# Second layer norm of batch pairs 1 and 2 around the sixth and seventh steps: statistics, engine choice, and the place of finish and store

A Trainium2 kernel in Tile, reviewed for correctness before it was run.

## The reference

~~~python
import numpy as np
import jax
import jax.numpy as jnp
def _softmax(x, axis=-1):
    return jax.nn.softmax(x, axis=axis)
def _gelu(x):
    return jax.nn.gelu(x, approximate=True)
def _silu(x):
    return jax.nn.silu(x)
def _sigmoid(x):
    return jax.nn.sigmoid(x)
def _layernorm(x, axis=-1, eps=1e-05):
    m = jnp.mean(x, axis=axis, keepdims=True)
    v = jnp.var(x, axis=axis, keepdims=True)
    return (x - m) / jnp.sqrt(v + eps)
def _scatter_add(tgt, idx, src, axis=0):
    return tgt.at[idx].add(src)
def _segment_sum(src, seg, n):
    return jax.ops.segment_sum(src, seg, n)
kernel_name = 'mk_xattn_seq_d1_seqx_r4_28c815'
def setup_inputs(seed: int=0):
    np.random.seed(seed)
    _w = jnp.asarray
    def _rec_inputs():
        import jax
        import jax.numpy as jnp
        _rk = jax.random.key(seed)
        x = -0.0002928 + 1 * jax.random.normal(jax.random.fold_in(_rk, 1), (128, 128, 256), jnp.float32)
        _lenS = 128 - jax.random.randint(jax.random.fold_in(_rk, 7), (128,), 0, max(1, 128 // 4) + 1, jnp.int32)
        _lenS2 = 128 - jax.random.randint(jax.random.fold_in(_rk, 8), (128,), 0, max(1, 128 // 4) + 1, jnp.int32)
        _ctx_1024P = jax.random.normal(jax.random.fold_in(_rk, 11), (128, 16, 256), jnp.float32)
        _ctx_1024c = jax.random.dirichlet(jax.random.fold_in(_rk, 511), 0.3 * jnp.ones((16,), jnp.float32), (128, 128))
        _ctx_1024t = jnp.einsum('bsk,bkd->bsd', _ctx_1024c, _ctx_1024P)
        _ctx_1024t = _ctx_1024t * jax.lax.rsqrt(jnp.mean(jnp.square(_ctx_1024t)) + 1e-12) * 0.953939
        ctx_1024 = -1.39393e-06 + 0.999914 * (_ctx_1024t + 0.3 * jax.random.normal(jax.random.fold_in(_rk, 611), (128, 128, 256), jnp.float32))
        return (x, ctx_1024)
    x, ctx_1024 = _rec_inputs()
    def _L0_xattn_setup():
        import jax, jax.numpy as jnp
        import numpy as np
        D_MODEL = 256
        N_HEADS = 16
        D_K = D_MODEL // N_HEADS
        D_FF = 1024
        B, S = (2, 512)
        LN_EPS = 1e-05
        NEG_INF = -1e+30
        def layer_norm(x, g, b):
            mu = jnp.mean(x, axis=-1, keepdims=True)
            var = jnp.mean(jnp.square(x - mu), axis=-1, keepdims=True)
            return (x - mu) * jax.lax.rsqrt(var + LN_EPS) * g + b
        key = jax.random.key(seed)
        ks = jax.random.split(key, 16)
        sd = 0.02
        inp = {'query': jax.random.normal(ks[0], (B, S, D_MODEL), jnp.float32), 'key': jax.random.normal(ks[1], (B, S, D_MODEL), jnp.float32), 'values': jax.random.normal(ks[2], (B, S, D_MODEL), jnp.float32), 'Wq': jax.random.normal(ks[3], (D_MODEL, D_MODEL), jnp.float32) * sd, 'bq': jnp.zeros((D_MODEL,), jnp.float32), 'Wk': jax.random.normal(ks[4], (D_MODEL, D_MODEL), jnp.float32) * sd, 'bk': jnp.zeros((D_MODEL,), jnp.float32), 'Wv': jax.random.normal(ks[5], (D_MODEL, D_MODEL), jnp.float32) * sd, 'bv': jnp.zeros((D_MODEL,), jnp.float32), 'Wo': jax.random.normal(ks[6], (D_MODEL, D_MODEL), jnp.float32) * sd, 'bo': jnp.zeros((D_MODEL,), jnp.float32), 'ln1_g': jnp.ones((D_MODEL,), jnp.float32), 'ln1_b': jnp.zeros((D_MODEL,), jnp.float32), 'W1': jax.random.normal(ks[7], (D_MODEL, D_FF), jnp.float32) * sd, 'b1': jnp.zeros((D_FF,), jnp.float32), 'W2': jax.random.normal(ks[8], (D_FF, D_MODEL), jnp.float32) * sd, 'b2': jnp.zeros((D_MODEL,), jnp.float32), 'ln2_g': jnp.ones((D_MODEL,), jnp.float32), 'ln2_b': jnp.zeros((D_MODEL,), jnp.float32), 'mask': 0}
        return inp
    _L0_xattn_all = _L0_xattn_setup()
    _L0_xattn_in = {k: v for k, v in _L0_xattn_all.items() if k in ('Wq', 'bq', 'Wk', 'bk', 'Wv', 'bv', 'Wo', 'bo', 'ln1_g', 'ln1_b', 'W1', 'b1', 'W2', 'b2', 'ln2_g', 'ln2_b')}
    del _L0_xattn_all
    return {'x': x, 'ctx_1024': ctx_1024, 'L0_xattn_Wq': _L0_xattn_in['Wq'], 'L0_xattn_bq': _L0_xattn_in['bq'], 'L0_xattn_Wk': _L0_xattn_in['Wk'], 'L0_xattn_bk': _L0_xattn_in['bk'], 'L0_xattn_Wv': _L0_xattn_in['Wv'], 'L0_xattn_bv': _L0_xattn_in['bv'], 'L0_xattn_Wo': _L0_xattn_in['Wo'], 'L0_xattn_bo': _L0_xattn_in['bo'], 'L0_xattn_ln1_g': _L0_xattn_in['ln1_g'], 'L0_xattn_ln1_b': _L0_xattn_in['ln1_b'], 'L0_xattn_W1': _L0_xattn_in['W1'], 'L0_xattn_b1': _L0_xattn_in['b1'], 'L0_xattn_W2': _L0_xattn_in['W2'], 'L0_xattn_b2': _L0_xattn_in['b2'], 'L0_xattn_ln2_g': _L0_xattn_in['ln2_g'], 'L0_xattn_ln2_b': _L0_xattn_in['ln2_b']}
def reference(x, ctx_1024, L0_xattn_Wq, L0_xattn_bq, L0_xattn_Wk, L0_xattn_bk, L0_xattn_Wv, L0_xattn_bv, L0_xattn_Wo, L0_xattn_bo, L0_xattn_ln1_g, L0_xattn_ln1_b, L0_xattn_W1, L0_xattn_b1, L0_xattn_W2, L0_xattn_b2, L0_xattn_ln2_g, L0_xattn_ln2_b):
    import jax
    import jax.numpy as jnp
    def _L0_xattn_ref(query, key, values, Wq, bq, Wk, bk, Wv, bv, Wo, bo, ln1_g, ln1_b, W1, b1, W2, b2, ln2_g, ln2_b, mask):
        import jax, jax.numpy as jnp
        import numpy as np
        D_MODEL = 256
        N_HEADS = 16
        D_K = D_MODEL // N_HEADS
        D_FF = 1024
        B, S = (2, 512)
        LN_EPS = 1e-05
        NEG_INF = -1e+30
        def layer_norm(x, g, b):
            mu = jnp.mean(x, axis=-1, keepdims=True)
            var = jnp.mean(jnp.square(x - mu), axis=-1, keepdims=True)
            return (x - mu) * jax.lax.rsqrt(var + LN_EPS) * g + b
        b, s, d = query.shape
        q = (query @ Wq + bq).reshape(b, s, N_HEADS, D_K).transpose(0, 2, 1, 3)
        k = (key @ Wk + bk).reshape(b, s, N_HEADS, D_K).transpose(0, 2, 1, 3)
        v = (values @ Wv + bv).reshape(b, s, N_HEADS, D_K).transpose(0, 2, 1, 3)
        scores = jnp.einsum('bhqd,bhkd->bhqk', q, k) / jnp.sqrt(jnp.float32(D_K))
        i = jnp.arange(s)[:, None]
        j = jnp.arange(s)[None, :]
        allowed = j < i + mask
        scores = jnp.where(allowed, scores, NEG_INF)
        attn = jax.nn.softmax(scores, axis=-1)
        if mask == 0:
            attn = attn.at[:, :, 0, :].set(0.0)
        ctx = jnp.einsum('bhqk,bhkd->bhqd', attn, v)
        ctx = ctx.transpose(0, 2, 1, 3).reshape(b, s, d)
        attn_out = ctx @ Wo + bo
        x = layer_norm(query + attn_out, ln1_g, ln1_b)
        ffn = jax.nn.relu(x @ W1 + b1) @ W2 + b2
        out = layer_norm(x + ffn, ln2_g, ln2_b)
        return out
    x = _L0_xattn_ref(x, ctx_1024, ctx_1024, L0_xattn_Wq, L0_xattn_bq, L0_xattn_Wk, L0_xattn_bk, L0_xattn_Wv, L0_xattn_bv, L0_xattn_Wo, L0_xattn_bo, L0_xattn_ln1_g, L0_xattn_ln1_b, L0_xattn_W1, L0_xattn_b1, L0_xattn_W2, L0_xattn_b2, L0_xattn_ln2_g, L0_xattn_ln2_b, 0)
    return x
_drawn_inputs = setup_inputs
def setup_inputs(seed=0):
    import zlib
    import numpy as np
    out = dict(_drawn_inputs(seed))
    spreads = {'L0_xattn_bq': (0.0, 0.8),
     'L0_xattn_bk': (0.0, 0.8),
     'L0_xattn_bv': (0.0, 0.1),
     'L0_xattn_bo': (0.0, 0.1),
     'L0_xattn_ln1_g': (1.0, 0.2),
     'L0_xattn_ln1_b': (0.0, 0.1),
     'L0_xattn_b1': (0.0, 0.1),
     'L0_xattn_b2': (0.0, 0.1),
     'L0_xattn_ln2_g': (1.0, 0.2),
     'L0_xattn_ln2_b': (0.0, 0.1)}
    factors = {'L0_xattn_Wq': 8.0, 'L0_xattn_Wk': 8.0}
    for name, (base, spread) in spreads.items():
        noise = np.random.default_rng([zlib.crc32(name.encode()), seed]).standard_normal(out[name].shape)
        drawn = base * np.exp(spread * noise) if base else spread * noise
        out[name] = jnp.asarray(drawn.astype(out[name].dtype))
    for name, factor in factors.items():
        out[name] = (out[name] * factor).astype(out[name].dtype)
    return out
~~~

## The kernel before

This version passed the check below.

Parts that the change does not touch are left out, as marked.

~~~python
from contextlib import ExitStack
import concourse.bass as bass
import concourse.tile as tile
from concourse import mybir
from concourse.masks import make_identity
from concourse._compat import with_exitstack
F32 = mybir.dt.float32
AF = mybir.ActivationFunctionType
ALU = mybir.AluOpType
AX = mybir.AxisListType
P = 128
NEG_INF = -1e30
LN_EPS = 1e-5
@with_exitstack
def tile_cross_attention_block(
    ctx: ExitStack,
    tc: tile.TileContext,
    x: bass.AP,
    c: bass.AP,
    Wq: bass.AP,
    Wk: bass.AP,
    Wv: bass.AP,
# ... lines 23 to 36 left out
):
    nc = tc.nc
    B, S, D = x.shape
    assert S == P
    DFF = W1.shape[1]
    H = 16
    DK = D // H
    KC = D // P
    FC = DFF // P
    TP = 2 * P
    NS = P // 32
    HH = H // 2
    NP = B // 2
    HP = P // 2
    QSCALE = 1.0 / DK ** 0.5
    ET = mybir.EngineType
# ... lines 53 to 55 left out
    const = ctx.enter_context(tc.tile_pool(name="const", bufs=1))
    loads = ctx.enter_context(tc.tile_pool(name="loads", bufs=3))
    proj = ctx.enter_context(tc.tile_pool(name="proj", bufs=2))
    soft = ctx.enter_context(tc.tile_pool(name="soft", bufs=1))
    ffn = ctx.enter_context(tc.tile_pool(name="ffn", bufs=2))
    small = ctx.enter_context(tc.tile_pool(name="small", bufs=2))
    dram = ctx.enter_context(
        tc.tile_pool(name="dram", bufs=2, space=bass.MemoryType.DRAM)
    )
    psum = ctx.enter_context(tc.tile_pool(name="psum", bufs=1, space=bass.MemoryType.PSUM))
    states = {}
    blocks_of, tokens_of = {}, {}
    def load(ps, both="xc"):
        n = len(ps)
        for which in both:
            src = x if which == "x" else c
            t = loads.tile(
# ... lines 73 to 82 left out
    def load_tokens(g, us=slice(0, 4)):
        if g not in tokens_of:
            tokens_of[g] = loads.tile([P, 4, D], F32, tag="x", name=f"x_{g}", bufs=2)
# ... lines 86 to 88 left out
    def weight(w, name):
        n = w.shape[0] // P
        t = const.tile([P, n, w.shape[1]], F32, tag=name, name=name)
        nc.sync.dma_start(t, w.rearrange("(k p) n -> p k n", p=P))
        return t
    def column(v, name):
        t = const.tile([P, v.shape[1]], F32, tag=name, name=name)
        nc.scalar.dma_start(t, v)
        return t
    def chunks(v, name):
        t = const.tile([P, KC], F32, tag=name, name=name)
        nc.scalar.dma_start(t, v.rearrange("o (k p) -> p (o k)", p=P))
        return t
    def row(v, name):
        t = const.tile([P, v.shape[1]], F32, tag=name, name=name)
# ... lines 104 to 108 left out
    c_first = loads.tile([P, 4, D], F32, tag="cb2", name="c_first", bufs=2)
# ... lines 110 to 115 left out
    power = const.tile([P, 2, 1], F32, tag="power", name="power")
    nc.gpsimd.memset(power, -0.5)
    ident = const.tile([P, P], F32, tag="ident", name="ident")
    make_identity(nc, ident)
    table = const.tile([P, 2, 1], F32, tag="table", name="table")
# ... lines 121 to 137 left out
    be1b_r = const.tile([P, D], F32, tag="be1b_r", name="be1b_r")
    neg = const.tile([P, 2, HP], F32, tag="neg", name="neg")
# ... lines 140 to 145 left out
    one = const.tile([1, P], F32, tag="one", name="one")
    nc.gpsimd.memset(one, 1.0)
    half4 = const.tile([P, 2, NS], F32, tag="half4", name="half4")
    half = const.tile([P, 2], F32, tag="half", name="half")
# ... lines 150 to 161 left out
    for i in range(2):
        vz = const.tile([P, 2, HH, 4, DK], F32, tag=f"vz{i}", name=f"vz{i}")
        nc.gpsimd.memset(vz, 0.0)
        vzs.append(vz)
        vd = const.tile([P, 2, HH, 2, DK], F32, tag=f"vd{i}", name=f"vd{i}")
        nc.gpsimd.memset(vd, 0.0)
        vds.append(vd)
    cxT = const.tile([P, KC, 2, P], F32, tag="cxT", name="cxT")
    nc.gpsimd.memset(cxT, 0.0)
    bov_r = const.tile([P, D], F32, tag="bov_r", name="bov_r")
    turns = [0]
    def at_bank(i, name):
        return psum.tile([P, 512], F32, tag=f"b{i}", name=name)
# ... lines 175 to 189 left out
    def across(dst, src, name, queue):
        n = src.shape[2]
        mid = dram.tile([NS, NS, 32, n], F32, tag=name[: name.index("_")], name=name)
# ... lines 193 to 197 left out
    def tokens(p, which):
        st = states.setdefault(p, {})
        st[which + "T"] = proj.tile([P, KC, TP], F32, tag=which + "T", name=f"{which}T_{p}")
# ... lines 201 to 203 left out
    def add_bo(p):
        st = states[p]
        st["xb"] = proj.tile([P, 2, D], F32, tag="xb", name=f"xb_{p}")
# ... lines 207 to 217 left out
    def queries(p):
        st = states[p]
        st["qT"] = proj.tile([P, KC, TP], F32, tag="qT", name=f"qT_{p}")
# ... lines 221 to 229 left out
    def project_keys(p):
        st = states[p]
        st["kT"] = proj.tile([P, KC, 2, TP], F32, tag="kT", name=f"kT_{p}")
# ... lines 233 to 271 left out
    def wide(name):
        return soft.tile([P, NS * (H + HH) * 32], F32, tag="wide", name=name, bufs=4)
    def room(p, hi):
# ... lines 275 to 280 left out
        st["nmx", hi] = small.tile([P, H], F32, tag=f"nmx{hi}", name=f"nmx{hi}_{p}")
# ... lines 282 to 347 left out
    ALL, ONE, TWO = slice(0, H), slice(0, HH), slice(HH, H)
    def sums(p, hi, part):
# ... lines 350 to 352 left out
        rs = small.tile([P, H], F32, tag=f"rs{hi}", name=f"rs{hi}_{p}_{part.start}")
        if ("su", hi) in st:
            su, rs = st["su", hi][:, part], rs[:, part]
        else:
            su = small.tile([P, H], F32, tag=f"su{hi}", name=f"su{hi}_{p}_{part.start}")
# ... lines 358 to 360 left out
        nc.gpsimd.tensor_tensor(
            sm[:, part, :], sm[:, part, :],
            rs[:, :, None].to_broadcast([P, part.stop - part.start, n]), ALU.mult,
        )
    def turn(p, hi, t):
# ... lines 366 to 371 left out
            st["sm", hi].rearrange("p h j -> p (h j)")[:, t * 1024 : (t + 1) * 1024].rearrange(
                "p (n j a) -> p n j a", j=NS, a=32
            ),
        )
    def bring(p, queue, which):
        st = states[p]
        if "pT" not in st:
            pT = st["pT whole"] = wide(f"pT_{p}").rearrange("p (i n) -> p i n", i=NS)
            st["pT"] = pT.rearrange("p i (n a) -> p i n a", a=32)
        for u in which:
            i, j = u // NS, u % NS
            queue.dma_start(
                st["pT whole"][32 * j : 32 * j + 32, i, :], st["tb"][32 * i : 32 * i + 32, j, :]
            )
    def turn_on_pe(p, hi, ts):
        st = states[p]
        sm = st["sm", hi].rearrange("p h j -> p (h j)")
        if "pT" not in st:
            pT = wide(f"pT_{p}").rearrange("p (i n) -> p i n", i=NS)
            st["pT"] = pT.rearrange("p i (n a) -> p i n a", a=32)
        for t in ts:
            pt = bank(f"ptp{hi}_{p}_{t}")
            for i in range(4):
                at = (4 * t + i) * P
                nc.tensor.transpose(pt[:, i * P : (i + 1) * P], sm[:, at : at + P], ident)
            n = 4 * t if hi else H + 4 * t
            nc.scalar.copy(
                st["pT"][:, :, n : n + 4, :].rearrange("p i n a -> p n i a"),
                pt.rearrange("p (n i a) -> p n i a", i=NS, a=32),
            )
    def weigh(p):
        st = states[p]
        pT = st.pop("pT")
        pc = at_bank(7, f"pc_{p}") if p > 1 else bank(f"pc_{p}")
        for m in range(KC):
            for s in range(2):
                at = (m * 2 + s) * P
                for j in range(NS):
                    nc.tensor.matmul(
                        pc[32 * j : 32 * j + 32, at : at + HP],
                        st["vd"][:, s, 4 * m + j].rearrange("p e d -> p (e d)"),
                        pT[:, 2 * s : 2 * s + 2, H + 2 * j + m, :],
                        start=True, stop=True,
                    )
            for s in range(2):
                at = (m * 2 + s) * P
                for e in range(2):
                    for j in range(NS):
                        nc.tensor.matmul(
                            pc[32 * j : 32 * j + 32, at + HP : at + P],
                            st["vz"][:, s, 4 * m + j, 2 * e : 2 * e + 2, :].rearrange(
                                "p e d -> p (e d)"
                            ),
                            pT[:, 2 * s : 2 * s + 2, 4 * j + 2 * m + e, :],
                            start=(e == 0), stop=(e == 1),
                        )
        st["pc"] = pc
    def context(p):
        pc = states[p].pop("pc").rearrange("p (u i) -> p u i", i=P)
        nc.scalar.copy(cxT.rearrange("p m s i -> p (m s) i")[:, :, 1:], pc[:, :, 1:])
    def attention_out(p):
        st = states[p]
        po = st["po"] = at_bank(5, f"po_{p}") if p > 1 else bank(f"po_{p}")
        for s in range(2):
            for k in range(KC):
                nc.tensor.matmul(
                    po[:, s * D : (s + 1) * D], cxT[:, k, s, :], wo[:, k, :],
                    start=(k == 0), stop=(k == KC - 1),
                )
    def stats(p, t, i):
        st = states[p]
        mv = st["mv", i] = small.tile([P, 2, 2], F32, tag=f"mv{i}", name=f"mv{i}_{p}")
        for s in range(2):
            bs = small.tile([P, 6], F32, tag="bs", name=f"bs{i}_{p}_{s}", bufs=4)
            nc.vector.bn_stats(bs, t[:, s])
            nc.vector.bn_aggr(mv[:, s], bs)
    def deviation(p, i):
        st = states[p]
        ve = small.tile([P, 2, 1], F32, tag=f"ve{i}", name=f"ve{i}_{p}")
        sd = st["sd", i] = small.tile([P, 2, 1], F32, tag=f"sd{i}", name=f"sd{i}_{p}")
        nc.gpsimd.tensor_scalar(ve, st["mv", i][:, :, 1:2], LN_EPS, None, ALU.add)
        nc.gpsimd.tensor_tensor(sd, ve, power, ALU.pow)
    def attention_sum(p):
        st = states[p]
        t1 = st["t1"] = ffn.tile([P, 2, D], F32, tag="t1", name=f"t1_{p}")
        nc.vector.tensor_tensor(
            t1, st.pop("po").rearrange("p (s d) -> p s d", s=2), st.pop("xb"), ALU.add
        )
    def attention_stats(p):
        stats(p, states[p]["t1"], 1)
        deviation(p, 1)
    def norm1(p):
        st = states[p]
        x1 = st["x1"] = ffn.tile([P, 2, D], F32, tag="x1", name=f"x1_{p}")
        t1, mv, sd = st.pop("t1"), st.pop(("mv", 1)), st.pop(("sd", 1))
        for s in range(2):
            if p != 1:
                nc.scalar.activation(
                    x1[:, s], t1[:, s], AF.Identity, bias=st["nb", 1][:, s], scale=sd[:, s]
                )
                continue
            nc.vector.tensor_scalar(
                x1[:, s], t1[:, s], mv[:, s, 0:1], sd[:, s], ALU.subtract, ALU.mult
            )
    def residual1(p, engine=nc.gpsimd):
        st = states[p]
        x1b = st["x1b"] = ffn.tile([P, 2, D], F32, tag="x1b", name=f"x1b_{p}", bufs=3)
        engine.tensor_tensor(
            x1b, st["x1"], g1_r[:, None, :].to_broadcast([P, 2, D]), ALU.mult
        )
        engine.tensor_tensor(
            x1b, x1b, be1b_r[:, None, :].to_broadcast([P, 2, D]), ALU.add
        )
    def shift(p, i):
        st = states[p]
        nb = st["nb", i] = small.tile([P, 2, 1], F32, tag=f"nb{i}", name=f"nb{i}_{p}")
        for s in range(2):
            nc.gpsimd.tensor_scalar(
                nb[:, s], st["mv", i][:, s, 0:1], st["sd", i][:, s], -1.0, ALU.mult, ALU.mult
            )
    def scale_and_shift(p):
        st = states[p]
        deviation(p, 2)
        shift(p, 2)
    def norm2(p):
        st = states[p]
        t2, sd, nb = st["t2"], st["sd", 2], st["nb", 2]
        for s in range(2):
            nc.scalar.activation(
                t2[:, s], t2[:, s], AF.Identity, bias=nb[:, s], scale=sd[:, s]
            )
    def finish(p):
        t2 = states[p]["t2"]
        nc.gpsimd.tensor_tensor(t2, t2, g2_r[:, None, :].to_broadcast([P, 2, D]), ALU.mult)
        nc.gpsimd.tensor_tensor(t2, t2, be2_r[:, None, :].to_broadcast([P, 2, D]), ALU.add)
    def norm_alone(t2, mean, sd):
        nc.vector.scalar_tensor_tensor(t2, t2, mean, g2_r, ALU.subtract, ALU.mult)
        nc.vector.scalar_tensor_tensor(t2, t2, sd, be2_r, ALU.mult, ALU.add)
    def store(p):
        nc.sync.dma_start(
            out[2 * p : 2 * p + 2].rearrange("b p d -> p b d"), states.pop(p)["t2"]
        )
    b1e_c = const.tile([P, FC], F32, tag="b1e_c", name="b1e_c")
    b1s = const.tile([P, DFF // NS], F32, tag="b1s", name="b1s")
    def fold_norm1():
        ps = bank("ps_b1")
        n = DFF // NS
        for k in range(KC):
            for j in range(NS):
                nc.tensor.matmul(
                    ps[32 * j : 32 * j + 1, :n].rearrange("o (p u) -> o p u", p=P),
                    be1_c[:, k : k + 1],
                    w1[:, k, j * n : (j + 1) * n].rearrange("d (u p) -> d p u", p=P),
                    start=(k == 0), stop=(k == KC - 1),
                )
        for j in range(NS):
            at = slice(32 * j, 32 * j + 1)
            nc.scalar.copy(b1s[at], ps[at, :n])
    def add_b1():
        for j in range(NS):
            nc.sync.dma_start(
                b1e_c[:, 2 * j : 2 * j + 2],
                b1s[32 * j : 32 * j + 1].rearrange("o (p u) -> o p u", p=P),
            )
    def scale_w1():
        for k in range(KC):
            nc.scalar.activation(
                w1[:, k, :], w1[:, k, :], AF.Identity, bias=0.0, scale=g1_c[:, k : k + 1]
            )
    def fold_values():
        ps = bank("ps_bv")
        for k in range(KC):
            nc.tensor.matmul(
                ps[:, :D], bvw[:, k, :], wo[:, k, :], start=(k == 0), stop=False
            )
        nc.tensor.matmul(ps[:, :D], one, bo_r[0:1], start=False, stop=True)
        return ps
    def add_values(ps):
        nc.scalar.copy(bov_r, ps[:, :D])
    def turn_x1(p, queue=nc.sync):
        st = states[p]
        tb = ffn.tile([P, NS, 4 * 32], F32, tag="tbx", name=f"tbx_{p}")
        nc.vector.transpose(
            tb.rearrange("p j (u a) -> p u j a", a=32),
            st["x1"].rearrange("p s (k j a) -> p (s k) j a", k=KC, a=32),
        )
        x1T = ffn.tile([P, NS, 4 * 32], F32, tag="x1T", name=f"x1T_{p}")
        across(x1T, tb, f"x1t_{p}", queue)
        st["x1T"] = x1T.rearrange("p i (s k a) -> p s i k a", s=2, k=KC)
    def turn_x1_on_pe(p):
        st = states[p]
        x1T = ffn.tile([P, NS, 4 * 32], F32, tag="x1T", name=f"x1T_{p}")
        st["x1T"] = x1T.rearrange("p i (s k a) -> p s i k a", s=2, k=KC)
        pt = transposed(st["x1"], f"ptn_{p}").rearrange(
            "p (k s i a) -> p k s i a", k=KC, s=2, i=NS
        )
        for k in range(KC):
            if p == 0:
                nc.scalar.activation(
                    st["x1T"][:, :, :, k, :], pt[:, k], AF.Identity,
                    bias=be1_c[:, k : k + 1], scale=g1_c[:, k : k + 1],
                )
            else:
                nc.scalar.copy(st["x1T"][:, :, :, k, :], pt[:, k])
    def hidden(p, fs, between=None, banks=(2, 3, 4, 0)):
        st = states[p]
        if fs[0] == 0:
            st["hT"] = ffn.tile([P, FC, TP], F32, tag="hT", name=f"hT_{p}", bufs=1)
        for f in fs[::2]:
            if p == 0:
                ph = bank(f"ph_{p}_{f}")
            else:
                ph = at_bank(banks[f // 2], f"ph_{p}_{f}")
            for i in range(2):
                for k in range(KC):
                    nc.tensor.matmul(
                        ph[:, i * TP : (i + 1) * TP].rearrange("p (s i a) -> p s i a", s=2, a=32),
                        w1[:, k, (f + i) * P : (f + i + 1) * P], st["x1T"][:, :, :, k, :],
                        start=(k == 0), stop=(k == KC - 1),
                    )
                    if p == 1:
                        empty(3 if f else 2)
            for i in range(2):
                nc.scalar.activation(
                    st["hT"][:, f + i, :], ph[:, i * TP : (i + 1) * TP], AF.Relu,
                    bias=(b1e_c if p else b1_c)[:, f + i : f + i + 1], scale=1.0,
                )
            if between:
                between(f)
    def second(p, s, fs=range(FC), pad=0):
        st = states[p]
        if s == 0 and fs[0] == 0:
            st["py"] = at_bank(6, f"py_{p}")
        for f in fs:
            nc.tensor.matmul(
                st["py"][:, s * D : (s + 1) * D], st["hT"][:, f, s * P : (s + 1) * P],
                w2[:, f, :], start=(f == 0), stop=(f == FC - 1),
            )
            for _ in range(pad):
                nc.tensor.nop(hint="pad", nofuse=True)
    def second_sum(p):
        st = states[p]
        t2 = st["t2"] = ffn.tile([P, 2, D], F32, tag="t2", name=f"t2_{p}")
        nc.vector.tensor_tensor(
            t2, st.pop("py").rearrange("p (s d) -> p s d", s=2), st.pop("x1b"), ALU.add
        )
    def mask_high(p, rs):
        st = states[p]
        for r in rs:
            ps = st["sps", 1][r].rearrange("p (n j) -> p n j", j=P)
            nc.vector.tensor_tensor(
                ps[:, :, HP:], ps[:, :, HP:], neg[:, 1, None, :].to_broadcast([P, 4, HP]), ALU.add
            )
        for r in rs:
            nc.vector.tensor_reduce(
                st["nmx", 1][:, 4 * r : 4 * r + 4],
                st["sps", 1][r].rearrange("p (n j) -> p n j", j=P), AX.X, ALU.max, negate=True,
            )
    def low_maximum(p):
        st = states[p]
        nc.vector.tensor_reduce(st["nmx", 0], st["sm", 0], AX.X, ALU.max, negate=True)
    def exponential_by_head(p, hi, heads, summed=False):
        st = states[p]
        if summed and ("su", hi) not in st:
            st["su", hi] = small.tile([P, H], F32, tag=f"sa{hi}", name=f"sa{hi}_{p}")
# ... lines 637 to 642 left out
    wt = const.tile([P, 4, FC // 2, P], F32, tag="wt", name="wt")
    def combine_w2():
        w = w2.rearrange("p (k e) (h d) -> p e h k d", e=2, h=2)
        nc.gpsimd.tensor_tensor(wt[:, 0], w[:, 0, 1], w[:, 0, 0], ALU.subtract)
        nc.gpsimd.tensor_tensor(wt[:, 1], w[:, 1, 1], wt[:, 0], ALU.subtract)
        nc.gpsimd.tensor_tensor(wt[:, 2], w[:, 1, 1], w[:, 0, 1], ALU.subtract)
        nc.gpsimd.tensor_tensor(wt[:, 3], w[:, 1, 0], wt[:, 1], ALU.subtract)
    def combine_hidden(p, engines):
        st = states[p]
        h = st["hT"].rearrange("p (k e) (s t) -> p e s k t", e=2, s=2)
        hs = st["hS"] = ffn.tile([P, 4, FC // 2, P], F32, tag="hS", name=f"hS_{p}", bufs=1)
        one, two = engines
        one.tensor_tensor(hs[:, 0], h[:, 0, 1], h[:, 1, 1], ALU.add)
        two.tensor_tensor(hs[:, 2], h[:, 0, 0], h[:, 0, 1], ALU.subtract)
        one.tensor_tensor(hs[:, 1], hs[:, 0], h[:, 0, 0], ALU.subtract)
        two.tensor_tensor(hs[:, 3], h[:, 1, 0], hs[:, 1], ALU.subtract)
    def second_by_seven(p):
        st = states[p]
# ... lines 661 to 680 left out
    def sum_of_seven(p):
        st = states[p]
        t2 = st["t2"] = ffn.tile([P, 2, D], F32, tag="t2", name=f"t2_{p}")
        t = t2.rearrange("p s (h d) -> p (s h) d", h=2)
        py, pz = st.pop("py"), st.pop("pz")
        x1b = st.pop("x1b").rearrange("p s (h d) -> p (s h) d", h=2)
# ... lines 687 to 698 left out
    NI = 2
    w1t = const.tile([P, 4, NI, P], F32, tag="w1t", name="w1t")
    def combine_w1():
        w = w1.rearrange("p k (i e f) -> p k e i f", e=2, f=P)[:, :, :, :NI]
        nc.gpsimd.tensor_tensor(w1t[:, 0], w[:, 0, 1], w[:, 0, 0], ALU.subtract)
        nc.gpsimd.tensor_tensor(w1t[:, 1], w[:, 1, 1], w1t[:, 0], ALU.subtract)
        nc.gpsimd.tensor_tensor(w1t[:, 2], w[:, 1, 1], w[:, 0, 1], ALU.subtract)
        nc.gpsimd.tensor_tensor(w1t[:, 3], w[:, 1, 0], w1t[:, 1], ALU.subtract)
    def combine_normed(p):
        st = states[p]
        x1T = st["x1T"]
        xs = st["xS"] = ffn.tile([P, 4, NS, 32], F32, tag="xS", name=f"xS_{p}", bufs=1)
        nc.gpsimd.tensor_tensor(xs[:, 0], x1T[:, 1, :, 0, :], x1T[:, 1, :, 1, :], ALU.add)
        nc.gpsimd.tensor_tensor(xs[:, 2], x1T[:, 0, :, 0, :], x1T[:, 1, :, 0, :], ALU.subtract)
        nc.gpsimd.tensor_tensor(xs[:, 1], xs[:, 0], x1T[:, 0, :, 0, :], ALU.subtract)
        nc.gpsimd.tensor_tensor(xs[:, 3], x1T[:, 0, :, 1, :], xs[:, 1], ALU.subtract)
    class Hidden:
        WHERE = {1: (2, 0), 6: (2, 1), 7: (3, 0), 4: (3, 1), 2: (4, 0), 3: (4, 1), 5: (5, 0)}
        def __init__(self, p):
            st = states[p]
            self.p, self.x1T, self.xs = p, st["x1T"], st["xS"]
            self.hT = st["hT"] = ffn.tile([P, FC, TP], F32, tag="hT", name=f"hT_{p}", bufs=1)
# ... lines 721 to 775 left out
    def second_half(p, s):
# ... lines 777 to 783 left out
        if s == 0:
            st["t2"] = ffn.tile([P, 2, D], F32, tag="t2", name=f"t2_{p}")
        nc.vector.tensor_tensor(st["t2"][:, s], py[:, :D], st["x1b"][:, s], ALU.add)
    warm = bank("warm")
    for i in range(12):
        nc.tensor.transpose(warm[:, i % 4 * P : (i % 4 + 1) * P], ident, ident)
    states[0] = {}
    for which, first in (("c", c_first[:, 0:2]), ("x", tokens_of[0][:, 0:2])):
        st = states[0]
        st[which + "T"] = proj.tile([P, KC, TP], F32, tag=which + "T", name=f"{which}T_0")
        pt = transposed(first, f"pt{which}_0")
        nc.vector.tensor_copy(st[which + "T"].rearrange("p k i -> p (k i)"), pt)
    bkh = const.tile([P, KC, 2], F32, tag="bkh", name="bkh")
    for m in range(KC):
        nc.vector.tensor_scalar(bkh[:, m, :], half, bk_c[:, m : m + 1], None, ALU.mult)
    bqs_c = const.tile([P, KC], F32, tag="bqs_c", name="bqs_c")
    nc.vector.tensor_scalar(bqs_c, bq_c, QSCALE, None, ALU.mult)
    bvw = const.tile([P, KC, P], F32, tag="bvw", name="bvw")
    nc.vector.memset(bvw[:, :, 0:1], 0.0)
    nc.vector.tensor_copy(bvw[:, :, 1:], bv_c[:, :, None].to_broadcast([P, KC, P - 1]))
    st["kT"] = proj.tile([P, KC, 2, TP], F32, tag="kT", name="kT_0")
    for m in range(KC):
# ... lines 806 to 811 left out
        for e in range(2):
# ... lines 813 to 817 left out
            else:
                nc.vector.tensor_scalar(
                    st["kT"][:, m, e, :], pk[:, :TP], half[:, e : e + 1],
                    bkh[:, m, e : e + 1], ALU.mult, ALU.add,
                )
    st["qT"] = proj.tile([P, KC, TP], F32, tag="qT", name="qT_0")
    for m in range(KC):
# ... lines 825 to 835 left out
        else:
            nc.vector.tensor_scalar(
                st["qT"][:, m, :], pq[:, :TP], QSCALE, bqs_c[:, m : m + 1],
                ALU.mult, ALU.add,
            )
    A, B = (0, 1), (2, 3)
    scores(0, 1)
    states[1] = {}
    for which, first in (("x", tokens_of[0][:, 2:4]), ("c", c_first[:, 2:4])):
        st = states[1]
        st[which + "T"] = proj.tile([P, KC, TP], F32, tag=which + "T", name=f"{which}T_1")
# ... lines 847 to 916 left out
    EVERY = range(NS * NS)
# ... lines 918 to 967 left out
    LATE_FIRST = (*EVERY[8:], *EVERY[:8])
    def fourth():
# ... lines 970 to 993 left out
        exponential(p, 0, ALL)
        turn(p, 1, 0)
        turn(p, 1, 1)
        attention_out(p - 1)
        attention_sum(p - 1)
        attention_stats(p - 1)
        shift(p - 1, 1)
        sums(p, 0, ALL)
        tokens(p + 2, "x")
        keys(p + 1)
        hidden(1, range(FC), lambda f: norm1(p - 1) if f == 2 else None)
        turn_x1(p - 1)
        turn(p, 0, 0)
        bring(p, nc.sync, LATE_FIRST)
        stats(0, states[0]["t2"], 2)
        scale_and_shift(0)
        norm2(0)
    def fifth():
        p = 4
        load_ahead(p)
        scores_both(p)
        mask(p, 0, B)
        mask(p, 1, A)
        maximum(p, 1, ONE)
        queries(p + 1)
        mask(p, 1, B)
        maximum(p, 1, TWO)
        exponential(p, 1, ONE)
        mask(p, 0, A)
        maximum(p, 0, ALL)
        keys(p + 1)
        exponential(p, 1, TWO)
        values(p)
        values_out(p)
        sums(p, 1, ONE)
        exponential(p, 0, ALL)
        sums(p, 1, TWO)
        sums(p, 0, ALL)
        tokens(p + 2, "x")
        tokens(p + 2, "c")
        second(1, 0)
        second(1, 1)
        combine_w2()
        turn(p, 1, 0)
        turn(p, 1, 1)
        turn(p, 0, 0)
        bring(p, nc.sync, LATE_FIRST)
        hidden(2, range(FC // 2))
    ONES, TWOS = range(HH), range(HH, H)
    POOL_ALONE = (nc.gpsimd, nc.gpsimd)
    def fall_in(p):
        weigh(p - 2)
        context(p - 2)
        scores_both(p)
        second_sum(1)
        finish(0)
        store(0)
        add_bo(p - 1)
        residual1(2)
        load_ahead(p)
        mask(p, 0, B)
        mask_high(p, A)
        exponential_by_head(p, 1, ONES)
        mask_high(p, B)
        exponential_by_head(p, 1, TWOS)
        mask(p, 0, A)
        low_maximum(p)
        queries(p + 1)
        exponential_by_head(p, 0, ONES)
        attention_out(p - 2)
        attention_sum(p - 2)
        attention_stats(p - 2)
        shift(p - 2, 1)
        project_keys(p + 1)
        values(p)
        sums(p, 1, ONE)
        sums(p, 1, TWO)
        def between(f):
            if f == 4:
                exponential_by_head(p, 0, TWOS[:4])
        hidden(2, range(FC // 2, FC), between, (2, 3, 2, 3))
        exponential_by_head(p, 0, TWOS[4:])
        copy_keys(p + 1)
        values_out(p)
        norm1(p - 2)
        tokens(p + 2, "x")
        tokens(p + 2, "c")
        turn(p, 1, 0)
        sums(p, 0, ALL)
        turn(p, 1, 1)
        second_half(2, 0)
    def sixth(p):
        weigh(p - 2)
        context(p - 2)
        scores_both(p)
        add_bo(p - 1)
        combine_w1()
        mask(p, 0, B)
        turn_x1(p - 3)
        mask_high(p, A)
        exponential_by_head(p, 1, ONES)
        turn(p - 1, 0, 0)
        bring(p - 1, nc.sync, LATE_FIRST)
        load_ahead(p)
        mask_high(p, B)
        exponential_by_head(p, 1, TWOS)
        mask(p, 0, A)
        low_maximum(p)
        exponential_by_head(p, 0, range(H))
        queries(p + 1)
        attention_out(p - 2)
        attention_sum(p - 2)
        attention_stats(p - 2)
        shift(p - 2, 1)
        norm1(p - 2)
        keys(p + 1)
        values(p)
        sums(p, 1, ONE)
        sums(p, 1, TWO)
        sums(p, 0, ALL)
        turn_x1(p - 2)
        residual1(p - 3)
        second_half(2, 1)
        hidden(p - 3, range(FC), lambda f: values_out(p) if f == 2 else None)
        tokens(p + 2, "x")
        tokens(p + 2, "c")
        turn(p, 1, 0)
        stats(p - 5, states[p - 5]["t2"], 2)
        turn(p, 1, 1)
        turn(p, 0, 0)
        scale_and_shift(p - 5)
        bring(p, nc.sync, LATE_FIRST)
        stats(p - 4, states[p - 4]["t2"], 2)
        scale_and_shift(p - 4)
    def step(p):
        last = p == NP - 1
        weigh(p - 2)
        context(p - 2)
        scores_both(p)
        if p == 7:
            norm2(p - 6)
        combine_hidden(p - 4, POOL_ALONE)
        if p == 7:
            finish(p - 6)
            store(p - 6)
        add_bo(p - 1)
        combine_normed(p - 3)
        load_ahead(p)
        mask(p, 0, B)
        if last:
            mask(p, 0, A)
        mask_high(p, A)
        exponential_by_head(p, 1, ONES, True)
        mask_high(p, B)
        exponential_by_head(p, 1, TWOS, True)
        if not last:
            mask(p, 0, A)
        low_maximum(p)
        exponential_by_head(p, 0, range(H), True)
        if not last:
            queries(p + 1)
        attention_out(p - 2)
        attention_sum(p - 2)
        attention_stats(p - 2)
        shift(p - 2, 1)
        norm1(p - 2)
        if not last:
            keys(p + 1)
        values(p)
        sums(p, 1, ONE)
        sums(p, 1, TWO)
        if p + 2 < NP:
            tokens(p + 2, "x")
            tokens(p + 2, "c")
        if p > 7:
            stats(p - 5, states[p - 5]["t2"], 2)
            scale_and_shift(p - 5)
        turn(p, 1, 0)
        second_by_seven(p - 4)
        sums(p, 0, ALL)
        residual1(p - 3)
        sum_of_seven(p - 4)
        turn_x1(p - 2)
        spread_values(p)
        h = Hidden(p - 3)
        h.run(1)
        h.run(6)
        h.keep()
        stack_values(p)
        h.u2()
        h.run(7)
        h.run(4)
        h.u3()
        h.run(2)
        h.run(3)
        h.run(5)
        h.rest()
        norm2(p - 5)
        h.plain([4], 0)
        h.relu(4)
        h.plain([5], 1)
        h.relu(5)
        h.plain([6], 2)
        h.relu(6)
        turn(p, 1, 1)
        h.plain([7], 0)
        h.relu(7)
        for f in range(2 * NI):
            h.relu(f)
        turn(p, 0, 0)
        bring(p, nc.sync, LATE_FIRST[: len(EVERY) // (1 + last)])
        finish(p - 5)
        store(p - 5)
        if last:
            stats(p - 4, states[p - 4]["t2"], 2)
            scale_and_shift(p - 4)
    third()
    fourth()
    fifth()
    fall_in(5)
    sixth(6)
    for p in range(7, NP):
        step(p)
    VECTOR_ALONE = (nc.vector, nc.vector)
    def behind(p):
        weigh(p)
        context(p)
        if p == NP - 2:
            bring(p + 1, nc.scalar, LATE_FIRST[len(EVERY) // 2 :])
        combine_hidden(p - 2, VECTOR_ALONE)
        norm2(p - 3)
        finish(p - 3)
        store(p - 3)
        second_by_seven(p - 2)
        attention_out(p)
        attention_sum(p)
        attention_stats(p)
        shift(p, 1)
        residual1(p - 1)
        sum_of_seven(p - 2)
        stats(p - 2, states[p - 2]["t2"], 2)
        scale_and_shift(p - 2)
        hidden(p - 1, range(FC), lambda f: norm1(p) if f == 0 else None)
        turn_x1(p)
    p = NP - 1
    add_bo(p)
    behind(p - 1)
    behind(p)
    combine_hidden(p - 1, VECTOR_ALONE)
    second_by_seven(p - 1)
    residual1(p, nc.vector)
    sum_of_seven(p - 1)
    hidden(p, range(FC), lambda f: norm2(p - 2) if f == 0 else None)
    finish(p - 2)
    store(p - 2)
    stats(p - 1, states[p - 1]["t2"], 2)
    deviation(p - 1, 2)
    for s in range(2):
        norm_alone(states[p - 1]["t2"][:, s], states[p - 1]["mv", 2][:, s, 0:1], states[p - 1]["sd", 2][:, s])
    store(p - 1)
    st = states[NP - 1]
    t2 = ffn.tile([P, 2, D], F32, tag="t2", name="t2_last")
    for s in range(2):
        py = at_bank(6 + s, f"py_last_{s}")
        for f in range(FC):
            nc.tensor.matmul(
                py[:, :D], st["hT"][:, f, s * P : (s + 1) * P], w2[:, f, :],
                start=(f == 0), stop=(f == FC - 1),
            )
        nc.vector.tensor_tensor(t2[:, s], py[:, :D], st["x1b"][:, s], ALU.add)
        bs = small.tile([P, 6], F32, tag="bs", name=f"bs_last_{s}", bufs=4)
        mv = small.tile([P, 2], F32, tag="mvl", name=f"mv_last_{s}")
        nc.vector.bn_stats(bs, t2[:, s])
        nc.vector.bn_aggr(mv, bs)
        sd = small.tile([P, 1], F32, tag="sdl", name=f"sd_last_{s}")
        nc.vector.tensor_scalar(sd, mv[:, 1:2], LN_EPS, None, ALU.add)
        nc.gpsimd.tensor_tensor(sd, sd, power[:, 0], ALU.pow)
        norm_alone(t2[:, s], mv[:, 0:1], sd)
        nc.sync.dma_start(out[2 * NP - 2 + s], t2[:, s])
_PLAIN = ["x", "ctx_1024", "L0_xattn_Wq", "L0_xattn_Wk", "L0_xattn_Wv", "L0_xattn_Wo", "L0_xattn_W1", "L0_xattn_W2"]
_COLUMNS = ["L0_xattn_bq", "L0_xattn_bk", "L0_xattn_b1"]
_ROWS = ["L0_xattn_bv", "L0_xattn_bo", "L0_xattn_b2", "L0_xattn_ln1_g", "L0_xattn_ln1_b", "L0_xattn_ln2_g", "L0_xattn_ln2_b"]
_OUTS = [((128, 128, 256), "float32")]
def kernel(**inputs):
    import numpy as _np
    import concourse.bacc as _bacc
    import concourse.tile as _tile
    from concourse import mybir as _mybir
    from concourse.bass_utils import run_bass_kernel_spmd as _run
    nc = _bacc.Bacc("TRN2", target_bir_lowering=False, num_devices=1)
    arrays, args = {}, []
    for name in _PLAIN + _COLUMNS + _ROWS:
        a = _np.asarray(inputs[name])
        if name in _COLUMNS:
            a = a.reshape(-1, P).T
        elif name in _ROWS:
            a = a.reshape(1, -1)
        a = _np.ascontiguousarray(a)
        arrays[f"in_{name}_dram"] = a
        args.append(nc.dram_tensor(f"in_{name}_dram", a.shape, _mybir.dt.from_np(a.dtype), kind="ExternalInput").ap())
    for i, (shape, dtype) in enumerate(_OUTS):
        dt = _mybir.dt.from_np(_np.dtype(dtype))
        args.append(nc.dram_tensor(f"out_{i}_dram", shape, dt, kind="ExternalOutput").ap())
    with _tile.TileContext(nc) as tc:
        tile_cross_attention_block(tc, *args)
    r = _run(nc, [arrays], core_ids=[0])
    got = tuple(r.results[0][f"out_{i}_dram"] for i in range(len(_OUTS)))
    return got[0]
~~~

## The change

The change relieves the start of step 7, where pair 1's second layer norm, its gain and bias, and its store all sat ahead of that step's own work. Pair 1 is now normalised on the Vector engine from mean and reciprocal deviation, so it needs no shift tile. Its `finish` and `store` move to the end of the step, beside those of pair 2. Pair 2's statistics move out of `sixth`, so that `stats(p - 5, ...)` and `scale_and_shift(p - 5)` run in every `step`, the first one included.

~~~diff
--- before.py
+++ after.py
@@ -498,8 +498,15 @@
         t2, sd, nb = st["t2"], st["sd", 2], st["nb", 2]
         for s in range(2):
             nc.scalar.activation(
                 t2[:, s], t2[:, s], AF.Identity, bias=nb[:, s], scale=sd[:, s]
+            )
+    def norm2_by_vector(p):
+        st = states[p]
+        t2, mv, sd = st["t2"], st["mv", 2], st["sd", 2]
+        for s in range(2):
+            nc.vector.tensor_scalar(
+                t2[:, s], t2[:, s], mv[:, s, 0:1], sd[:, s], ALU.subtract, ALU.mult
             )
     def finish(p):
         t2 = states[p]["t2"]
         nc.gpsimd.tensor_tensor(t2, t2, g2_r[:, None, :].to_broadcast([P, 2, D]), ALU.mult)
@@ -1120,23 +1127,16 @@
         turn(p, 1, 0)
         stats(p - 5, states[p - 5]["t2"], 2)
         turn(p, 1, 1)
         turn(p, 0, 0)
-        scale_and_shift(p - 5)
+        deviation(p - 5, 2)
         bring(p, nc.sync, LATE_FIRST)
-        stats(p - 4, states[p - 4]["t2"], 2)
-        scale_and_shift(p - 4)
     def step(p):
         last = p == NP - 1
         weigh(p - 2)
         context(p - 2)
         scores_both(p)
-        if p == 7:
-            norm2(p - 6)
         combine_hidden(p - 4, POOL_ALONE)
-        if p == 7:
-            finish(p - 6)
-            store(p - 6)
         add_bo(p - 1)
         combine_normed(p - 3)
         load_ahead(p)
         mask(p, 0, B)
@@ -1164,11 +1164,12 @@
         sums(p, 1, TWO)
         if p + 2 < NP:
             tokens(p + 2, "x")
             tokens(p + 2, "c")
-        if p > 7:
-            stats(p - 5, states[p - 5]["t2"], 2)
-            scale_and_shift(p - 5)
+        if p == 7:
+            norm2_by_vector(p - 6)
+        stats(p - 5, states[p - 5]["t2"], 2)
+        scale_and_shift(p - 5)
         turn(p, 1, 0)
         second_by_seven(p - 4)
         sums(p, 0, ALL)
         residual1(p - 3)
@@ -1201,8 +1202,11 @@
         for f in range(2 * NI):
             h.relu(f)
         turn(p, 0, 0)
         bring(p, nc.sync, LATE_FIRST[: len(EVERY) // (1 + last)])
+        if p == 7:
+            finish(p - 6)
+            store(p - 6)
         finish(p - 5)
         store(p - 5)
         if last:
             stats(p - 4, states[p - 4]["t2"], 2)
~~~

## The check

The check is the build for the chip, then a run in the instruction-level simulator with its race detector on. The run must end, and the outputs must be finite and agree with the reference within bounds. The ways it can end:

A. it passes
B. a data race: two accesses to the same memory (SBUF, PSUM or DRAM) that nothing orders, a PSUM bank conflict among them
C. a semaphore race: a wait that different increments can meet, or an increment or clear that is not ordered with a wait and can change what the wait sees
D. deadlock or hang: instructions wait on each other for ever, whether the build finds the cycle, the simulator stops, or the run times out
E. NaN or inf turns up in an output or on the way
F. wrong values: finite, but they differ from the reference by more than the check allows
G. a read of memory that was never written or still holds another tile's data, or an access out of bounds
H. the build refuses the kernel: no space, an operand or instruction that the hardware rules do not allow, or a check of the builder such as low-precision accumulation
I. the chip stops the program with an error

## The review, before the run

**Slots of tag `t2`: the riskiest place.** The pool `ffn` has `bufs=2`, and none of the `t2` allocations overrides it.
- `t2_1` is written by `second_sum(1)` in `fall_in`. `t2_2` is written by `second_half(2, 0)` and `second_half(2, 1)`. Both are alive when step 7 begins.
- `sum_of_seven(p - 4)` with p = 7 writes `t2_3` and needs the slot of `t2_1`.
- Before the change, `store(1)` stood at the top of step 7. Now `finish(p - 6)` and `store(p - 6)` stand after `bring`, well behind `sum_of_seven(3)`. In code order three tiles want two slots.

This is a deadlock only if the release of `t2_1` depends on `t2_3`. The accessors of `t2_1` still to come are `norm2_by_vector(1)`, two in-place GpSimd operations in `finish(1)`, and one DMA.
- `norm2_by_vector(1)` reads `t2_1`, `mv2_1` and `sd2_1`, all complete from `sixth`.
- `finish(1)` adds only `g2_r` and `be2_r`.
- `store(1)` writes `out[2:4]`, a region no other store touches.

None of them takes a new slot or reads anything derived from `t2_3`. `sum_of_seven(3)` can be held back while these ready instructions go ahead, so there is a valid order. The release includes the DMA read, so `t2_3` cannot overwrite bytes still being stored. The cost is a possible Vector stall.

**Knock-on of a late `sum_of_seven(3)`.** The banks of `py` and `pz`, and `x1b_3`, stay held longer, so later users of those banks wait. The chain that frees `t2_1` uses no PSUM, so no cycle closes through a bank. From step 8 on, `t2_4` takes the slot of `t2_2`, whose store is at the end of step 7 as before.

**Small tiles, two slots per tag.**
- `mv2_1` lives from `sixth` to `norm2_by_vector(1)`. `mv2_2` takes the other slot, since `mv2_0` ended with `scale_and_shift(0)`.
- `sd2_1` and `sd2_2` fit in the same way.
- `nb2_1` is no longer made. Only `norm2` reads `st["nb", 2]`, and pair 1 no longer goes through it.
- `bs` has four slots and each is used up at once by `bn_aggr`.

**Dictionary order.** `store(1)` pops `states[1]`. The last lookups before it are in `norm2_by_vector(1)` and `finish(1)`, both earlier. `stats(2, states[2]["t2"], 2)` precedes `norm2(2)` and the pop in `store(2)`.

**Each pair once.** Pair 1 has stats and deviation in `sixth`, then normalisation, finish and store in step 7. Pair 2 has stats, deviation and shift in step 7 before `norm2(p - 5)`. Pairs 3 to 58 had the same calls under `if p > 7`; dropping the condition changes only p = 7. The tail under `if last:` is untouched.

**Shapes and operands.** `mv[:, s, 0:1]` and `sd[:, s]` are both fp32 [P, 1]. This is the form `norm1` already uses for p = 1, with `ALU.subtract, ALU.mult`. The two pointer scalars share a dtype, which the Trainium skill's page on DVE scalar operands requires. Output and input are exactly the same range, as in `norm_alone`, so there is no partial overlap.

**Numerics.** `sd` is `(var + LN_EPS)` to the power -0.5, so `(x - mean) * sd` equals the former `x * sd + (-mean * sd)` up to rounding. Variance is not recomputed after the in-place write, because `stats(1)` runs in `sixth`.

**Races and semaphores.** No manual semaphore is added. `t2_1` passes from Vector to GpSimd to DMA through tracked tile accesses. No tile is added, so SBUF use is unchanged.

Least trusted: the first write of `t2_3` in `sum_of_seven(3)`, which relies on `finish(1)` and `store(1)` being scheduled ahead of their place in the code.

Chances: A 74%, B 2%, C 1%, D 17%, E 1%, F 2%, G 1%, H 1%, I 1%.

Forecast: A.

## The result

The version deadlocked.

~~~text
DeadlockException: Deadlock detected!
Tile t2_3_2298 (needed by I-2299, InstTensorTensor from kernel.py::696) is waiting for a slot of tag 't2' of pool 'ffn' (bufs=2); all of that tag's slots are held by t2_1_1491, t2_2_1649.
Tile ph_4_6_2352 (needed by I-2353, InstMatmult from kernel.py::778) is waiting for a slot of tag 'b2' of pool 'psum' (bufs=1); all of that tag's slots are held by phs_4_2_2316.
If the tiles on a line above must be live at the same time, raise bufs= for their tag or give some of them another tag.
  line 1301, in kernel: with _tile.TileContext(nc) as tc:
~~~

## Why

**The fault.** In step 7 the tag `t2` needs three live tiles and has two slots. `ffn` is opened with `bufs=2`, and no `t2` allocation overrides it. In the call `step(7)`, code order for this tag is now:

1. `t2_1` and `t2_2` are live from earlier: `second_sum(1)` in `fall_in`, and `second_half(2, 0)` and `second_half(2, 1)`.
2. `norm2_by_vector(p - 6)` changes `t2_1` in place.
3. `sum_of_seven(p - 4)` first writes `t2_3`.
4. `norm2(p - 5)` changes `t2_2`.
5. `finish(p - 6)` and `store(p - 6)` make the last accesses to `t2_1`.
6. `finish(p - 5)` and `store(p - 5)` make the last accesses to `t2_2`.

The waiter `t2_3` stands at 3, and the last users of both holders stand at 5 and 6. The first line of the message says the same: `t2_3_2298` waits, and `t2_1_1491, t2_2_1649` hold both slots.

Before the change, `store(p - 6)` stood at the top of step 7. At point 3 only `t2_2` and `t2_3` were live. From step 8 on the count is at most two in both versions.

**Why no reordering saved it.** By data alone, `finish(1)` and `store(1)` need nothing from `t2_3`. The build still did not get `t2_1` released. A possible link is the order kept on the engines and DMA queues. `turn_x1(p - 2)` follows `sum_of_seven(p - 4)` directly. It starts with `nc.vector.transpose` and passes `nc.sync` to `across`. `bring(p, nc.sync, ...)` follows later, and `store(p - 6)` is an `nc.sync.dma_start` behind both.

Suppose Vector stops at the first write of `t2_3`, and the sync queue keeps its order. Then the transpose waits, its DMAs wait, `store(1)` waits behind them, and `t2_1` is never freed. The engine of I-2299, the body of `across` and most of `Hidden` are in lines left out, and the message prints no ready list. So the exact link is not settled.

**The second line.** Step 7 runs `Hidden(4)`, and `h.plain([6], 2)` matches the name `ph_4_6`. By instruction number, the holder `phs_4_2_2316` comes after I-2299 and before the waiter's I-2353. The readers that would free bank 2 are in lines left out. If they are Vector work behind I-2299, this line is a consequence. The diff changes no bank assignment, and the version before built with the same banks.

**Repair.** None is shown. One is to put `finish(p - 6)` and `store(p - 6)` directly after `norm2_by_vector(p - 6)` in the first `if p == 7:` block, ahead of `sum_of_seven(p - 4)` (not run). The last access to `t2_1` then precedes the first write of `t2_3` in code order, and two slots are enough. This cures the count.

`bufs=3` for `t2` would also provide for three live tiles, at 2 × 256 × 4 = 2 KiB more per partition. Whether SBUF has that room is not shown (not run).

**Not involved.** The Vector form of the normalisation, the dropped shift tile for pair 1, and the moved statistics of pair 2 do not lengthen the life of any `t2` tile past the first write of `t2_3`.

## On a chip

The build stops with the exception, so no program exists that could reach a chip. The tool message supports only that. Nothing shown tells what a chip would do with the same order of work.

## The review in hindsight

The review found the place, counted it correctly ("In code order three tiles want two slots"), and gave D 17%, but it forecast A.

The step that went wrong is "`sum_of_seven(3)` can be held back while these ready instructions go ahead, so there is a valid order." It rests on "This is a deadlock only if the release of `t2_1` depends on `t2_3`", which was tested by data dependences, new slots and PSUM banks, not by the order on engines and queues. That the scheduler would find the valid order was assumed. The order on each engine and DMA queue between the two points was never walked.

Much of that walk can be made on printed lines. After `sum_of_seven(p - 4)` comes `turn_x1(p - 2)`, a Vector transpose whose DMAs go to `nc.sync`. Then comes `bring(p, nc.sync, ...)`, and only then `store(p - 6)`, also on `nc.sync`. If I-2299 runs on Vector and both orders are kept, a stop at `t2_3` therefore reaches the very store that frees the slot.

The review called the cost "a possible Vector stall" and followed the delay to the banks and `x1b_3`, but did not ask what stands behind that stall on Vector and on the sync queue. The checks of numerics, operands, dictionary order and small tiles are not contradicted by the result.

## What to carry to other kernels

When the last use of a tile is moved later, list in code order every first write and every last use of its tag, and compare the live count with `bufs`. If the count exceeds `bufs` at a first write, do not rely on the scheduler to run the freeing instructions early when, on an engine or DMA queue whose order is kept, they stand behind that write or behind work that waits for it: here they had no data dependence on the waiter, and the build still deadlocked. Walk each engine and DMA queue between the blocked write and the freeing store. Give special care to the one trip that carries an extra tile, as the `p == 7` case does here.
